# A change to a kernel

A Trainium2 kernel in Tile for eight cores. Each change is traced through the code before it is run; then its result is given, and at the end why.

## The inputs

From the reference program:

~~~python
kernel_name = 'mk_sandwich_d1_jaxref_r4_263028'
_drawn_inputs = setup_float32
def setup_float32(seed: int=0):
    np.random.seed(seed)
    _w = jnp.asarray
    def _L0_attn_setup():
        import jax, jax.numpy as jnp
        import numpy as np
        B, S, DM = (2, 512, 512)
        H, KVH, HD = (16, 4, 128)
        REP = H // KVH
        ROPE_BASE = 10000.0
        EPS = 1e-06
        def _rope_tables(seq_len, dim):
            inv_freq = 1.0 / ROPE_BASE ** (jnp.arange(0, dim, 2, dtype=jnp.float32) / dim)
            t = jnp.arange(seq_len, dtype=jnp.float32)
            freqs = jnp.outer(t, inv_freq)
            emb = jnp.concatenate([freqs, freqs], -1)
            return (jnp.cos(emb), jnp.sin(emb))
        def _rotate_half(x):
            d = x.shape[-1] // 2
            return jnp.concatenate([-x[..., d:], x[..., :d]], axis=-1)
        key = jax.random.key(0)
        k0, k1, k2, k3, k4 = jax.random.split(key, 5)
        w = lambda k, o, i: jax.random.normal(k, (o, i), jnp.float32) * (1.0 / np.sqrt(i))
        return {'x': jax.random.normal(k0, (B, S, DM), jnp.float32), 'Wq': w(k1, H * HD, DM), 'Wk': w(k2, KVH * HD, DM), 'Wv': w(k3, KVH * HD, DM), 'Wo': w(k4, DM, H * HD)}
    _L0_attn_in = _L0_attn_setup()
    def _L0_ffn_setup():
        import jax, jax.numpy as jnp
        import numpy as np
        def _sparsify_2to4(h):
            B, S, I = h.shape
            g = h.reshape(B, S, I // 4, 4)
            a = jnp.abs(g)
            _, idx = jax.lax.top_k(a, 2)
            pos = jnp.arange(4)
            mask = (pos == idx[..., 0:1]) | (pos == idx[..., 1:2])
            return (g * mask.astype(g.dtype)).reshape(B, S, I)
        key = jax.random.key(0)
        k1, k2, k3, k4 = jax.random.split(key, 4)
        B, S, H, I = (4, 512, 512, 2048)
        x = jax.random.normal(k1, (B, S, H), dtype=jnp.float32)
        w_gate = jax.random.normal(k2, (H, I), dtype=jnp.float32) / np.sqrt(H)
        w_up = jax.random.normal(k3, (H, I), dtype=jnp.float32) / np.sqrt(H)
        w_down = jax.random.normal(k4, (I, H), dtype=jnp.float32) / np.sqrt(I)
        return {'x': x, 'w_gate': w_gate, 'w_up': w_up, 'w_down': w_down}
    _L0_ffn_in = _L0_ffn_setup()
    _d = {'L0_attn_x': _L0_attn_in['x'], 'L0_attn_Wq': _L0_attn_in['Wq'], 'L0_attn_Wk': _L0_attn_in['Wk'], 'L0_attn_Wv': _L0_attn_in['Wv'], 'L0_attn_Wo': _L0_attn_in['Wo'], 'L0_ffn_w_gate': _L0_ffn_in['w_gate'], 'L0_ffn_w_up': _L0_ffn_in['w_up'], 'L0_ffn_w_down': _L0_ffn_in['w_down']}
    _x0 = _d['L0_attn_x']
    _d['L0_attn_x'] = jax.random.normal(jax.random.fold_in(jax.random.key(0), 1), (2, 1024, 512), dtype=_x0.dtype)
    del _x0
    return _d
def setup_float32(seed=0):
    import zlib
    import numpy as np
    out = dict(_drawn_inputs(seed))
    spreads = {}
    factors = {}
    for name, (base, spread) in spreads.items():
        noise = np.random.default_rng([zlib.crc32(name.encode()), seed]).standard_normal(out[name].shape)
        drawn = base * np.exp(spread * noise) if base else spread * noise
        out[name] = jnp.asarray(drawn.astype(out[name].dtype))
    for name, factor in factors.items():
        out[name] = (out[name] * factor).astype(out[name].dtype)
    return out
def setup_inputs():
    return {k: jnp.asarray(v).astype(jnp.bfloat16) for k, v in setup_float32(0).items()}
~~~

## The kernel

This version passes the check below.

~~~python
import numpy as np
import ml_dtypes
import concourse.bass as bass
from concourse import mybir
from concourse.libnrt import (
    PhysicalAddress,
    get_dma_mask_from_physical,
    logical_to_physical_core_id,
)
BF = mybir.dt.bfloat16
F32 = mybir.dt.float32
U16 = mybir.dt.uint16
ALU = mybir.AluOpType
ACTF = mybir.ActivationFunctionType
POOL = mybir.EngineType.Pool
SPE = mybir.EngineType.SP
S = 1024
D = 512
NH = 4
HD = 128
NT = 8
N_WARM = 6
HSCALE = 2.0**-40
def input_shard_spec():
    g = ("core_b", "hbm")
    return {
        "L0_attn_x": ("core_a", None, None),
        "L0_attn_Wq": (g, None),
        "L0_attn_Wk": (g, None),
        "L0_attn_Wv": (g, None),
        "L0_attn_Wo": (None, g),
    }
def _rope_tables():
    inv = 1.0 / 10000.0 ** (np.arange(0, HD, 2, dtype=np.float32) / HD)
    fr = np.outer(np.arange(S, dtype=np.float32), inv.astype(np.float32)).T
    c = np.concatenate([np.cos(fr)] * 2, 0).reshape(HD, 8, 1, 128)
    s = np.concatenate([np.sin(fr), -np.sin(fr)], 0).reshape(HD, 8, 1, 128)
    return np.concatenate([c, s], 2).astype(ml_dtypes.bfloat16)
def _arm_rank(arm):
    return arm.logical % 8, arm.logical - arm.logical % 8
def _peer(arm, rank):
    _, base = _arm_rank(arm)
    phys = logical_to_physical_core_id(base + rank, arm.node_id_4, trn_type="TRN2")
    me = int(arm) % 128
    return PhysicalAddress.from_phys(phys, node_id=arm.node_id_4), get_dma_mask_from_physical(me, phys)
def kernel(tc, ins, outs):
    nc = tc.nc
    V, A, G, SP = nc.vector, nc.scalar, nc.gpsimd, nc.sync
    x, wq, wk, wv, wo = (ins["L0_attn_" + n] for n in ("x", "Wq", "Wk", "Wv", "Wo"))
    wg, wu, wd = (ins["L0_ffn_w_" + n] for n in ("gate", "up", "down"))
    rope_d = nc.inline_tensor(_rope_tables(), name="rope")
    pid = nc.sync.partition_id()
    j_own = pid % 4
    with (
        tc.tile_pool(name="const", bufs=1) as cp,
        tc.tile_pool(name="work", bufs=2) as wp,
        tc.tile_pool(name="small", bufs=4) as sp_,
        tc.tile_pool(name="psum", bufs=1, space=bass.MemoryType.PSUM) as pp,
        tc.tile_pool(name="psum_m", bufs=3, space=bass.MemoryType.PSUM) as pm,
    ):
        XT = [cp.tile([128, 4, 4, 128], BF, name=f"xT_all{h}") for h in range(2)]
        R = [cp.tile([128, 4, D], BF, name=f"recv{h}") for h in range(2)]
        O = [cp.tile([128, 8, D], BF, name="outall0")] + [cp.tile([128, 8, D // 2], BF, name=f"outall1{c}") for c in range(2)]
        mhalf = cp.tile([128, 1], F32, name="mhalf")
        V.memset(mhalf[:], -0.5)
        ones = cp.tile([128, 128], BF, name="ones")
        idn = cp.tile([128, 128], BF, name="idn")
        V.memset(ones[:], 1.0)
        tri = cp.tile([128, 128], BF, name="tri")
        G.affine_select(tri[:], ones[:], pattern=[[1, 128]], compare_op=ALU.is_ge, fill=0.0, base=0, channel_multiplier=-1)
        G.affine_select(idn[:], ones[:], pattern=[[1, 128]], compare_op=ALU.is_equal, fill=0.0, base=0, channel_multiplier=-1)
        xs = cp.tile([128, 2, D], BF, name="xs")
        wkv_sb = cp.tile([128, 2, D], BF, name="wkv_sb")
        wq_sb = cp.tile([128, 4, D], BF, name="wq_sb")
        wo_sb = cp.tile([128, 4, D], BF, name="wo_sb")
        rope = cp.tile([128, NT, 2, 128], BF, name="rope_sb")
        xo = cp.tile([128, 2, D], BF, name="xo")
        wg_sb = cp.tile([128, 4, 2048], BF, name="wg_sb")
        wu_sb = cp.tile([128, 4, 2048], BF, name="wu_sb")
        wd_sb = cp.tile([128, 4, 4, D], BF, name="wd_sb")
        wqr = wq[:, :].rearrange("(o p) d -> p o d", p=128)
        SP.dma_start(out=xs[:, 0, :], in_=x[0, 0:128, :])
        A.dma_start(out=wq_sb[:, 0:2], in_=wqr[:, 0:2])
        SP.dma_start(out=xs[:, 1, :], in_=x[0, 128:256, :])
        A.dma_start(out=wq_sb[:, 2:4], in_=wqr[:, 2:4])
        SP.dma_start(out=xo[:, 0, :], in_=x[0, bass.ds(j_own * 128, 128), :])
        SP.dma_start(out=wkv_sb[:, 0, :], in_=wk[:, :])
        SP.dma_start(out=wkv_sb[:, 1, :], in_=wv[:, :])
        SP.dma_start(out=xo[:, 1, :], in_=x[0, bass.ds(j_own * 128 + 512, 128), :])
        SP.dma_start(out=rope[:, 0:2], in_=rope_d[:, 0:2])
        SP.dma_start(out=wo_sb[:], in_=wo[:, :].rearrange("(o p) d -> p o d", p=128))
        SP.dma_start(out=rope[:, 2:8], in_=rope_d[:, 2:8])
        def load_wd(q):
            wdr = wd[:, :].rearrange("(b p j) d -> p b j d", p=128, j=4)
            SP.dma_start(out=wd_sb[:, 2 * q : 2 * q + 2], in_=wdr[:, 2 * q : 2 * q + 2])
        def load_ffn(q):
            w, dst = ((wg, wg_sb), (wu, wu_sb))[q % 2]
            hs = slice(q // 2 * 1024, (q // 2 + 1) * 1024)
            SP.dma_start(out=dst[:, :, hs], in_=w[:, hs].rearrange("(k p) i -> p k i", p=128))
        with tc.collective(
            replica_groups=[list(range(8))],
            shared_outs=[t[:] for t in XT + R + O],
            sems=10,
        ) as cc:
            ET = mybir.EngineType
            with tc.manual_schedule(engines={ET.PE, ET.DVE, ET.Activation, ET.Pool, ET.SP}):
                _body(tc, nc, locals(), outs[0])
def _body(tc, nc, L, out):
    V, A, G, PE, SP = nc.vector, nc.scalar, nc.gpsimd, nc.tensor, nc.sync
    cp, wp, sp_, pp, pm, cc = (L[n] for n in ("cp", "wp", "sp_", "pp", "pm", "cc"))
    xs, xo, XT, R, O, idn, rope = (L[n] for n in ("xs", "xo", "XT", "R", "O", "idn", "rope"))
    wg_sb, wu_sb, wd_sb, mhalf, tri = (L[n] for n in ("wg_sb", "wu_sb", "wd_sb", "mhalf", "tri"))
    def ps(shape, dt=F32):
        return pm.tile(shape, dt, name="m", tag="m")
    def bn(src):
        st6 = sp_.tile([128, 6], F32, name="st")
        V.bn_stats(st6[:], src)
        return st6
    def aggr(st6):
        mv = sp_.tile([128, 2], F32, name="mv")
        V.bn_aggr(mv[:], st6[:])
        return mv
    def rstd(mv, eps=1e-5):
        r = sp_.tile([128, 1], F32, name="rstd")
        ve = sp_.tile([128, 1], F32, name="ve")
        V.tensor_scalar(ve[:], mv[:, 1:2], eps, None, op0=ALU.add)
        G.tensor_tensor(r[:], ve[:], mhalf[:], op=ALU.pow)
        return mv, r
    def small():
        return sp_.tile([128, 1], F32, name="sm", bufs=12)
    def aggr1(name, st6):
        m = cp.tile([128, 2], F32, name=name)
        V.bn_aggr(m[:], st6[:])
        return m
    def rstd1(m):
        r = sp_.tile([128, 1], F32, name="rstd")
        V.tensor_scalar(m[:, 1:2], m[:, 1:2], 1e-5, None, op0=ALU.add)
        G.tensor_tensor(r[:], m[:, 1:2], mhalf[:], op=ALU.pow)
        return m, r
    def apply(src, mr):
        mv, r = mr
        xn = wp.tile([128, D], BF, name="xn")
        V.tensor_scalar(xn[:], src, mv[:, 0:1], r[:], op0=ALU.subtract, op1=ALU.mult)
        return xn
    def transposes(p, src):
        for k in range(4):
            PE.transpose(p[:, k, :], src[:, k * 128 : (k + 1) * 128], idn[:])
    def wtrans(name, src, copy, tag=None):
        dst = cp.tile([128, 4, 128], BF, name=name)
        p = pp.tile([128, 4, 128], BF, name="wt", tag=tag) if tag else ps([128, 4, 128], BF)
        transposes(p, src)
        copy(dst[:], p[:])
        return dst
    def wtrans_o(o, copy):
        p = ps([128, 4, 128], BF)
        transposes(p, L["wo_sb"][:, o, :])
        copy(woT[:, :, o, :], p[:])
    wqT = [None] * 4
    woT = cp.tile([128, 4, 4, 128], BF, name="woT")
    xk = [cp.tile([128, 4, 128], BF, name=f"xk{i}") for i in range(2)]
    xw = [cp.tile([128, 4, 128], BF, name=f"xw{h}") for h in range(2)]
    xT = xk + [XT[0][:, 2], XT[0][:, 3]] + [XT[1][:, j] for j in range(4)]
    raw = [cp.tile([128, 6 * 128 + 1], BF, name=f"raw{i}") for i in range(3)]
    for t in raw:
        V.memset(t[:, 768:769], 1.0)
    f = [cp.tile([128, 5, 128], BF, name=f"f{i}") for i in range(2)]
    part = [cp.tile([128, 4, D], BF, name=f"part{h}") for h in range(2)]
    S_ps = pp.tile([128, 129], F32, name="S_ps", tag="acc")
    st = {}
    def xpose(xn, dst, copy=A.copy):
        p = ps([128, 4, 128], BF)
        transposes(p, xn)
        copy(dst, p[:])
    def send_x(h):
        for arm in tc.SwitchCoreId([POOL], n=256):
            me, _ = _arm_rank(arm)
            tr = []
            for j in range(4):
                pa, mask = _peer(arm, me // 4 * 4 + j)
                tr.append(
                    bass.RemoteDMATransfer(
                        dma_engine_mask=0xF << (4 * j) & mask,
                        srcs=[xw[h][:].rearrange("p k t -> p (k t)")],
                        dsts=[bass.Dst(XT[h][:, me % 4].rearrange("p k t -> p (k t)"), rid=pa.rid, pnc=pa.pnc, write_sem=cc.sems[6 + h].sem)],
                        alu_op=bass.HOSTGEN_ALU_COPY,
                    )
                )
            cc.remote_dma_fused(tr)
    def wait_x(h):
        cc.wait_inc(cc.sems[6 + h], 16, acquire=[XT[h][:]])
    def s_kk(i):
        if i < NT - 1:
            p = ps([128, 128], BF)
            PE.transpose(p[:], f[i % 2][:, 4, :], idn[:])
            kk = wp.tile([128, 128], BF, name="kk")
            A.copy(kk[:], p[:])
            st["kk", i] = kk
    def s_proj_q(i):
        s_q_mm(i)
        s_q_evac(i)
    def s_q_mm(i):
        p = pp.tile([128, 512], F32, name="psA", tag="psA")
        for o in range(4):
            for k in range(4):
                PE.matmul(p[:, o * 128 : (o + 1) * 128], lhsT=wqT[o][:, k, :], rhs=xT[i][:, k, :], start=k == 0, stop=k == 3)
        st["q", i] = p
    def s_q_evac(i):
        A.copy(raw[i % 3][:, 0:512], st["q", i][:])
    def s_proj_k(i):
        p = pp.tile([128, 512], F32, name="psB", tag="psB")
        st["kv", i] = p
        for k in range(4):
            PE.matmul(p[:, 0:128], lhsT=wkT[:, k, :], rhs=xT[i][:, k, :], start=k == 0, stop=k == 3)
    def s_proj_v(i):
        p = st["kv", i]
        for k in range(4):
            PE.matmul(p[:, 128:256], lhsT=xT[i][:, k, :], rhs=wvT[:, k, :], start=k == 0, stop=k == 3)
    def s_kv_evac(i):
        A.copy(raw[i % 3][:, 512:768], st["kv", i][:, 0:256])
    def s_rope(i):
        run(*rope_steps(i))
    def rope_steps(i, first=V):
        q = raw[i % 3][:, 0:640].rearrange("p (o t) -> p o t", t=128)
        bc = lambda n, lo, hi: rope[lo:hi, i, n, :].unsqueeze(1).to_broadcast([hi - lo, 5, 128])
        a = wp.tile([128, 5, 128], BF, name="ra")
        b = wp.tile([128, 5, 128], BF, name="rb")
        r = wp.tile([128, 5, 128], BF, name="rr")
        st["r", i] = r
        return [
            lambda: first.tensor_tensor(a[:], q, bc(0, 0, 128), op=ALU.mult),
            lambda: V.tensor_tensor(b[0:64], q[64:128], bc(1, 64, 128), op=ALU.mult),
            lambda: V.tensor_tensor(b[64:128], q[0:64], bc(1, 0, 64), op=ALU.mult),
            lambda: V.tensor_tensor(r[:], a[:], b[:], op=ALU.add),
        ]
    def s_exp(i):
        e = wp.tile([128, 5, 128], BF, name="re")
        A.activation(e[:], st["r", i][:], ACTF.Exp)
        st["e", i] = e
    def s_lin(i):
        rl = wp.tile([128, 5, 128], BF, name="rl")
        V.tensor_scalar(rl[:], st["r", i][:], 0.0, 1.0, op0=ALU.max, op1=ALU.add)
        st["rl", i] = rl
    def s_feat(i):
        V.tensor_tensor(f[i % 2][:], st["e", i][:], st["rl", i][:], op=ALU.min)
    def s_score(i, on_dve=False, masks=True):
        t = f[i % 2]
        p = ps([128, 4, 128])
        PE.matmul(p[:], lhsT=t[:, 4, :], rhs=t[:, 0:4, :], start=True, stop=True)
        st["sc", i] = []
        if on_dve:
            for h in range(2):
                sc = wp.tile([128, 2, 128], BF, name=f"sc{h}")
                V.tensor_tensor(sc[:], p[:, 2 * h : 2 * h + 2, :], tri[:].unsqueeze(1).to_broadcast([128, 2, 128]), op=ALU.mult)
                st["sc", i].append(sc)
            return
        st["sps"] = p
        for h in range(2):
            s_mask(i, h, s_evac(h)) if masks else None
    def s_evac(h):
        s_raw = wp.tile([128, 2, 128], BF, name="s_raw")
        A.copy(s_raw[:], st["sps"][:, 2 * h : 2 * h + 2, :])
        return s_raw
    def s_mask(i, h, s_raw):
        sc = wp.tile([128, 2, 128], BF, name=f"sc{h}")
        G.affine_select(sc[:], s_raw[:], pattern=[[0, 2], [1, 128]], compare_op=ALU.is_ge, fill=0.0, base=0, channel_multiplier=-1)
        st["sc", i].append(sc)
    def s_av(i, hs=range(4)):
        v = raw[i % 3][:, 640:769]
        if hs[0] == 0:
            st["ndt"] = pp.tile([128, 2, 512], F32, name="wide", tag="wide")
        nd = st["ndt"]
        for h in hs:
            o = nd[:, h // 2, (h % 2) * 129 : (h % 2 + 1) * 129]
            if i > 0:
                PE.matmul(o, lhsT=f[i % 2][:, h, :], rhs=st["S", i - 1][:], start=True, stop=False)
            PE.matmul(o, lhsT=st["sc", i][h // 2][:, h % 2, :], rhs=v, start=i == 0, stop=True)
        st["nd", i] = nd[:, :, 0:258].rearrange("p a (b e) -> p a b e", e=129)
    def s_state(i):
        if i < NT - 1:
            PE.matmul(S_ps[:], lhsT=st["kk", i][:], rhs=raw[i % 3][:, 640:769], start=i == 0, stop=i == NT - 2, skip_group_check=True)
            Sb = wp.tile([128, 129], BF, name="S_sb")
            st["S", i] = Sb
            A.copy(Sb[:], S_ps[:])
    def s_den(i):
        rd = sp_.tile([128, 2, 2, 1], F32, name="rd")
        st["rd", i] = rd
        V.tensor_scalar(rd[:], st["nd", i][:, :, :, 128:129], 1e-6, None, op0=ALU.add)
    def s_recip(i):
        rd = st["rd", i]
        V.reciprocal(rd[:], rd[:])
    def s_on(i):
        on = wp.tile([128, 2, 2, 128], BF, name="on")
        V.tensor_tensor(on[:], st["nd", i][:, :, :, 0:128], st["rd", i][:].to_broadcast([128, 2, 2, 128]), op=ALU.mult)
        st["on", i] = on
    def s_on_act(i, heads=range(2)):
        if heads[0] == 0:
            st["on", i] = wp.tile([128, 2, 2, 128], BF, name="on")
        on, nd, rd = st["on", i], st["nd", i], st["rd", i]
        for a in heads:
            for b in range(2):
                A.activation(on[:, a, b, :], nd[:, a, b, 0:128], ACTF.Copy, scale=rd[:, a, b, :])
    def s_on_split(i):
        on = wp.tile([128, 2, 2, 128], BF, name="on")
        nd, rd = st["nd", i], st["rd", i]
        st["on", i] = on
        V.tensor_tensor(on[:, 0], nd[:, 0, :, 0:128], rd[:, 0].to_broadcast([128, 2, 128]), op=ALU.mult)
        for b in range(2):
            A.activation(on[:, 1, b, :], nd[:, 1, b, 0:128], ACTF.Copy, scale=rd[:, 1, b, :])
    def s_oT(i):
        oT = wp.tile([128, 4, 128], BF, name="oT")
        p = ps([128, 4, 128], BF)
        transposes(p, st["on", i][:].rearrange("p a b e -> p (a b e)"))
        A.copy(oT[:], p[:])
        st["oT", i] = oT
    def s_wo(i):
        s_wo_mm(i)
        s_wo_more(i, range(2, 4))
        s_part(i)
    def s_wo_mm(i, tag=None):
        y = pp.tile([128, D], F32, name=f"yo_{tag}", tag=tag) if tag else ps([128, D])
        st["yo", i] = y
        s_wo_more(i, range(2))
    def s_wo_more(i, hbs):
        y = st["yo", i]
        for hb in hbs:
            PE.matmul(y[:], lhsT=st["oT", i][:, hb, :], rhs=woT[:, hb, :, :].rearrange("p o c -> p (o c)"), start=hb == 0, stop=hb == 3)
    def s_part(i):
        A.copy(part[i // 4][:, i % 4, :], st["yo", i][:])
    def send_part(h, tiles):
        for arm in tc.SwitchCoreId([POOL], n=256):
            me, _ = _arm_rank(arm)
            tr = []
            for j in tiles:
                pa, mask = _peer(arm, me // 4 * 4 + j)
                assert mask == 0xFFFF
                tr.append(
                    bass.RemoteDMATransfer(
                        dma_engine_mask=mask if len(tiles) == 1 else 0xFF << (8 * (j % 2)) & mask,
                        srcs=[part[h][:, j, :]],
                        dsts=[bass.Dst(R[h][:, me % 4, :], rid=pa.rid, pnc=pa.pnc, write_sem=cc.sems[h].sem)],
                        alu_op=bass.HOSTGEN_ALU_COPY,
                    )
                )
            cc.remote_dma_fused(tr)
    def wait_part(h):
        for arm in tc.SwitchCoreId([POOL], n=256):
            me, _ = _arm_rank(arm)
            cc.wait_inc(cc.sems[h], 32 if me % 4 < 2 else 64, acquire=[R[h][:]])
    x2 = [cp.tile([128, D], F32, name=f"x2_{u}") for u in range(2)]
    x2T = [cp.tile([128, 4, 128], BF, name=f"x2T{u}") for u in range(2)]
    xoc = [cp.tile([128, D], F32, name=f"xoc{u}") for u in range(2)]
    pre = {}
    def u_xoc(u):
        G.tensor_scalar(xoc[u][:], xo[:, u, :], pre[u][:, 0:1], -1.0, op0=ALU.subtract, op1=ALU.mult)
    def u_sum(u):
        y = ps([128, D]) if u else pp.tile([128, D], F32, name="y0", tag="psB")
        for j in range(4):
            PE.matmul(y[:], lhsT=idn[:], rhs=R[u][:, j, :], start=j == 0, stop=j == 3)
        st["y", u] = y
    def u_stat(u):
        run(*stat_steps(u))
    def stat_steps(u):
        st6 = sp_.tile([128, 6], F32, name="st")
        mv = sp_.tile([128, 2], F32, name="mv")
        r = sp_.tile([128, 1], F32, name="rstd")
        ve = sp_.tile([128, 1], F32, name="ve")
        st["ly", u] = mv, r
        return [
            lambda: V.bn_stats(st6[:], st["y", u][:]),
            lambda: V.bn_aggr(mv[:], st6[:]),
            lambda: V.tensor_scalar(ve[:], mv[:, 1:2], 1e-5, None, op0=ALU.add),
            lambda: G.tensor_tensor(r[:], ve[:], mhalf[:], op=ALU.pow),
        ]
    def u_cov(u):
        junk = wp.tile([128, D], BF, name="junk", bufs=1)
        c = small()
        V.scalar_tensor_tensor(junk[:], st["y", u][:], 2.0 / D, xoc[u][:], op0=ALU.mult, op1=ALU.mult, accum_out=c[:])
        st["cov", u] = c
    def u_z1(u):
        (mv, r), c, mvx = st["ly", u], st["cov", u], pre[u]
        a, ve, r2, mr_, w = (small() for _ in range(5))
        st["z", u] = None, mr_, r2, w
        return [
            lambda: V.scalar_tensor_tensor(a[:], mv[:, 1:2], r[:], c[:], op0=ALU.mult, op1=ALU.subtract),
            lambda: V.tensor_tensor(mr_[:], mv[:, 0:1], r[:], op=ALU.mult),
            lambda: V.scalar_tensor_tensor(ve[:], a[:], r[:], mvx[:, 1:2], op0=ALU.mult, op1=ALU.add),
            lambda: G.tensor_tensor(r2[:], ve[:], mhalf[:], op=ALU.pow),
            lambda: V.tensor_tensor(w[:], mvx[:, 0:1], mr_[:], op=ALU.subtract),
        ]
    def u_z2(u):
        _, mr_, r2, w = st["z", u]
        (mv, r) = st["ly", u]
        z = wp.tile([128, D], F32, name="z")
        V.scalar_tensor_tensor(z[:], st["y", u][:], r[:], xoc[u][:], op0=ALU.mult, op1=ALU.subtract)
        st["z", u] = z, mr_, r2, w
    def u_xn(u):
        z, mr_, r2, w = st["z", u]
        xn = wp.tile([128, D], BF, name="xn")
        V.tensor_scalar(xn[:], z[:], mr_[:], r2[:], op0=ALU.subtract, op1=ALU.mult)
        st["xn2", u] = xn
    def u_T(u):
        z, mr_, r2, w = st["z", u]
        p = ps([128, 4, 128], BF)
        transposes(p, st["xn2", u])
        A.copy(x2T[u][:], p[:])
    def u_x2(u):
        z, mr_, r2, w = st["z", u]
        A.activation(x2[u][:], z[:], ACTF.Identity, bias=w[:])
    def u_gate(u, b):
        if b % 2 == 0 and (u, b) != (0, 0):
            gu = [ps([128, 512])[:], ps([128, 512])[:]]
        else:
            gu = [pp.tile([128, 512], F32, name=n, tag=n)[:] for n in ("psA", "psB")]
        st["gu", u, b] = gu
        u_gu(u, b, 0, wg_sb)
    def u_up(u, b):
        u_gu(u, b, 1, wu_sb)
    def u_gu_half(u, b, half):
        if half == 0:
            st["gu", u, b] = [pp.tile([128, 512], F32, name=n, tag=n)[:] for n in ("psA", "psB")]
        u_gu(u, b, 0, wg_sb, (range(1), range(1, 4))[half])
    def block_halves(u, b):
        if b % 2:
            g, *ups = [pp.tile([128, 512], F32, name=n, tag=n)[:] for n in ("psA", "psB")] + [ps([128, 256])[:]]
        else:
            g, *ups = ps([128, 512])[:], ps([128, 256])[:], pp.tile([128, 256], F32, name="uw", tag="wide")[:]
        st["gu", u, b] = g, ups
        u_gu(u, b, 0, wg_sb)
        u_sg(u, b)
        for h in range(2):
            for j in (2 * h, 2 * h + 1):
                for k in range(4):
                    PE.matmul(ups[h][:, (j % 2) * 128 : (j % 2 + 1) * 128], lhsT=wu_sb[:, k, bass.ds(b * 512 + j, 128, step=4)], rhs=x2T[u][:, k, :], start=k == 0, stop=k == 3)
            A.activation(st["act", u, b][1][:, h * 256 : (h + 1) * 256], ups[h][:, 0:256], ACTF.Copy, scale=HSCALE)
    def acts(u, *bs):
        sg, ub = (wp.tile([128, len(bs), 512], BF, name=f"{n}{len(bs)}", bufs=3 - len(bs)) for n in ("sg", "ub"))
        for i, b in enumerate(bs):
            st["act", u, b] = sg[:, i], ub[:, i]
        st["act", u, bs] = sg, ub
    def u_sg(u, b):
        A.activation(st["act", u, b][0], st["gu", u, b][0], ACTF.Silu)
    def u_ub(u, b):
        A.activation(st["act", u, b][1], st["gu", u, b][1], ACTF.Copy, scale=HSCALE)
    def block(u, b):
        u_gate(u, b)
        u_sg(u, b)
        u_up(u, b)
        u_ub(u, b)
    def u_gu(u, b, n, w, js=range(4)):
        for j in js:
            for k in range(4):
                PE.matmul(st["gu", u, b][n][:, j * 128 : (j + 1) * 128], lhsT=w[:, k, bass.ds(b * 512 + j, 128, step=4)], rhs=x2T[u][:, k, :], start=k == 0, stop=k == 3)
    def sel(u, *bs, last=(V,)):
        n = len(bs)
        sh = [128, n, 4, 128]
        hm = wp.tile(sh, BF, name=f"hm{n}")
        hh, m = (wp.tile(sh, BF, name=f"{t}{n}", bufs=3 - n) for t in ("hh", "mask"))
        key = wp.tile(sh, U16, name=f"key{n}", bufs=3 - n)
        hi, lo = (wp.tile([128, n, 2, 128], U16, name=f"{t}{n}", bufs=3 - n) for t in ("hi", "lo"))
        t1, t2, t3 = (wp.tile([128, n, 1, 128], U16, name=f"{t}{n}", bufs=3 - n) for t in ("t1", "t2", "t3"))
        sg, ub = st["act", u, bs]
        direct = u == 1 and bs[0] >= 2
        for i, b in enumerate(bs):
            st["hm", u, b] = hm[:, i]
        hb = hh[:].bitcast(U16)
        flat = lambda t: t[:].rearrange("p b e -> p (b e)")
        rank = lambda j: V.tensor_scalar(key[:, :, j, :], hb[:, :, j, :], 2, 3 - j, op0=ALU.logical_shift_left, op1=ALU.bitwise_or)
        hf = hh[:].rearrange("p b j t -> p (b j t)")
        def half(h):
            c = slice(h * 256, (h + 1) * 256)
            V.tensor_tensor(hf[:, c], flat(ub)[:, c], flat(sg)[:, c], op=ALU.mult)
        if direct:
            head = [lambda: half(0), lambda: rank(0), lambda: rank(1), lambda: half(1), lambda: rank(2), lambda: rank(3)]
        else:
            head = [lambda: V.tensor_tensor(hf, flat(ub), flat(sg), op=ALU.mult), lambda: rank(0), lambda: rank(2), lambda: rank(1), lambda: rank(3)]
        return head + [
            lambda: V.tensor_tensor(hi[:], key[:, :, 0:2, :], key[:, :, 2:4, :], op=ALU.max),
            lambda: V.tensor_tensor(lo[:], key[:, :, 0:2, :], key[:, :, 2:4, :], op=ALU.min),
            lambda: V.tensor_tensor(t1[:], hi[:, :, 0:1, :], hi[:, :, 1:2, :], op=ALU.min),
            lambda: V.tensor_tensor(t2[:], lo[:, :, 0:1, :], lo[:, :, 1:2, :], op=ALU.max),
            lambda: V.tensor_tensor(t3[:], t1[:], t2[:], op=ALU.max),
            lambda: V.tensor_tensor(m[:], key[:], t3[:].to_broadcast(sh), op=ALU.is_ge),
        ] + [
            lambda i=i, e=e, js=js: e.tensor_tensor(hm[:, i, js], hh[:, i, js], m[:, i, js], op=ALU.mult)
            for i, es in enumerate(last)
            for e, js in (zip(es, (slice(0, 2), slice(2, 4))) if isinstance(es, tuple) else ((es, slice(0, 4)),))
        ]
    def run(*steps):
        for f_ in steps:
            f_()
    def u_down(u, b, js=range(4)):
        if b == 0:
            st["d", u] = [ps([128, D // 2]), pp.tile([128, D // 2], F32, name="d1", tag="wide")] if u else [pp.tile([128, D], F32, name="d0", tag="acc")]
        n = D // len(st["d", u])
        for i, d in enumerate(st["d", u]):
            for j in js:
                PE.matmul(d[:], lhsT=st["hm", u, b][:, j, :], rhs=wd_sb[:, b, j, i * n : (i + 1) * n], start=b == 0 and j == 0, stop=b == 3 and j == 3)
    def ln4(u, fold=False):
        ds = st["d", u]
        n = D // len(ds)
        b6 = sp_.tile([128, len(ds), 6], F32, name=f"b6{u}")
        mv = sp_.tile([128, 2], F32, name="mv")
        nm, ve, r = small(), small(), small()
        dc = wp.tile([128, D], F32, name="dc", bufs=1)
        o = [cp.tile([128, n], BF, name=f"o{u}{i}") for i in range(len(ds))]
        st["o", u] = o
        def center():
            for i, d in enumerate(ds):
                A.activation(dc[:, i * n : (i + 1) * n], d[:], ACTF.Identity, bias=nm[:], scale=r[:] if fold else 1.0)
        steps = [lambda i=i, d=d: V.bn_stats(b6[:, i, :], d[:]) for i, d in enumerate(ds)]
        steps += [
            lambda: V.bn_aggr(mv[:], b6[:].rearrange("p n s -> p (n s)")),
            lambda: V.tensor_scalar(ve[:], mv[:, 1:2], 1e-5 * HSCALE**2, None, op0=ALU.add),
            lambda: G.tensor_tensor(r[:], ve[:], mhalf[:], op=ALU.pow),
        ]
        if fold:
            steps.append(lambda: V.scalar_tensor_tensor(nm[:], mv[:, 0:1], -1.0, r[:], op0=ALU.mult, op1=ALU.mult))
            last = lambda: G.tensor_tensor(o[0][:], dc[:], x2[u][:], op=ALU.add)
        else:
            steps.append(lambda: V.tensor_scalar(nm[:], mv[:, 0:1], -1.0, None, op0=ALU.mult))
            def last():
                for i in range(len(ds)):
                    c = slice(i * n, (i + 1) * n)
                    V.scalar_tensor_tensor(o[i][:], dc[:, c], r[:], x2[u][:, c], op0=ALU.mult, op1=ALU.add)
        return steps, center, last
    PIECES = [[(0, 2, 3)], [(1, 4, 5), (2, 8, 9)]]
    def u_out(u):
        for arm in tc.SwitchCoreId([POOL], n=256):
            me, _ = _arm_rank(arm)
            pa, mask = _peer(arm, 0)
            for (t, *sem), o in zip(PIECES[u], st["o", u]):
                cc.remote_dma_fused(
                    [
                        bass.RemoteDMATransfer(
                            dma_engine_mask=mask,
                            srcs=[o[:]],
                            dsts=[bass.Dst(O[t][:, me, :], rid=pa.rid, pnc=pa.pnc, write_sem=cc.sems[sem[me // 4]].sem)],
                            alu_op=bass.HOSTGEN_ALU_COPY,
                        )
                    ]
                )
    def u_store(u):
        n = D // len(PIECES[u])
        for arm in tc.SwitchCoreId([POOL, SPE, mybir.EngineType.Activation], n=256):
            me, _ = _arm_rank(arm)
            if me == 0:
                for c, (t, *sem) in enumerate(PIECES[u]):
                    for b, e in enumerate((SP, A)):
                        cc.wait_inc(cc.sems[sem[b]], (64, 32)[b], acquire=[O[t][:, 4 * b : 4 * b + 4, :]])
                        e.dma_start(
                            out=out[b, u * 512 : (u + 1) * 512, c * n : (c + 1) * n].rearrange("(j p) d -> p j d", p=128),
                            in_=O[t][:, 4 * b : 4 * b + 4, :],
                        )
    warm = cp.tile([128, 512], BF, name="warm")
    V.memset(warm[:], 0.0)
    def keep_warm(n):
        p = pp.tile([128, 512], F32, name="warm_ps", tag="psA")
        for _ in range(n):
            PE.matmul(p[:], lhsT=warm[:, 0:128], rhs=warm[:], start=True, stop=True)
    keep_warm(N_WARM)
    wq_sb, wkv_sb = L["wq_sb"], L["wkv_sb"]
    mr0 = rstd1(aggr1("mv0", bn(xs[:, 0, :])))
    b1 = bn(xs[:, 1, :])
    wqT[0] = wtrans("wqT0", wq_sb[:, 0, :], A.copy)
    xn0 = apply(xs[:, 0, :], mr0)
    wqT[1] = wtrans("wqT1", wq_sb[:, 1, :], A.copy)
    mr1 = rstd1(aggr1("mv1", b1))
    bw = bn(xo[:, 0, :])
    xpose(xn0, xk[0][:])
    wqT[2] = wtrans("wqT2", wq_sb[:, 2, :], V.tensor_copy)
    pre[0] = aggr1("mvw0", bw)
    mw0 = rstd1(pre[0])
    xn1 = apply(xs[:, 1, :], mr1)
    wqT[3] = wtrans("wqT3", wq_sb[:, 3, :], A.copy)
    wkT = wtrans("wkT", wkv_sb[:, 0, :], A.copy, "wide")
    wvT = wtrans("wvT", wkv_sb[:, 1, :], V.tensor_copy, "psB")
    xw0 = apply(xo[:, 0, :], mw0)
    b1 = bn(xo[:, 1, :])
    def load_ffn(qs):
        for q in qs:
            G.memset((wg_sb, wu_sb)[q % 2][0:1, 0, q // 2 * 1024 : q // 2 * 1024 + 1], 0.0)
        for q in qs:
            L["load_ffn"](q)
    s_proj_q(0)
    s_proj_k(0)
    xpose(xw0, xw[0][:], V.tensor_copy)
    send_x(0)
    s_proj_v(0)
    s_kv_evac(0)
    xpose(xn1, xk[1][:])
    wtrans_o(0, A.copy)
    load_ffn((0,))
    for i in range(6):
        if i >= 2:
            s_den(i - 2)
            s_recip(i - 2)
        if i == 2:
            s_on(0)
        if i >= 1:
            s_feat(i - 1)
        if i == 1:
            wait_x(0)
        if i in (1, 2):
            s_proj_k(i + 1)
            s_proj_v(i + 1)
            s_kv_evac(i + 1)
        if i == 2:
            s_q_mm(3)
        if i >= 1:
            s_score(i - 1)
            s_kk(i - 1)
        if i == 0:
            s_proj_k(1)
            s_proj_v(1)
        if i not in (1, 2):
            s_kv_evac(i + 1)
        if i == 0:
            wtrans_o(1, A.copy)
        if i >= 2:
            if i > 2:
                s_on(i - 2)
            if i > 2:
                s_q_mm(i + 1)
            s_oT(i - 2)
            if i == 2:
                wait_x(1)
            s_proj_k(i + 2)
            s_proj_v(i + 2)
            if i == 2:
                wtrans_o(3, A.copy)
        if i == 0:
            rs = rope_steps(0)
            run(rs[0])
            pre[1] = aggr1("mvw1", b1)
            run(rs[1])
            mw1 = rstd1(pre[1])
            run(*rs[2:])
        else:
            s_rope(i)
        s_lin(i)
        if i == 0:
            xw1 = apply(xo[:, 1, :], mw1)
        if i == 1:
            s_proj_q(2)
        s_exp(i)
        if i >= 2:
            s_q_evac(i + 1)
        if i == 0:
            s_proj_q(1)
        if i == 0:
            xpose(xw1, xw[1][:])
            send_x(1)
            load_ffn((1, 2, 3))
        if i == 1:
            s_av(0)
            s_state(0)
            wtrans_o(2, A.copy)
        if i == 5:
            s_wo(3)
            send_part(0, (3,))
        if i >= 2:
            s_av(i - 1)
            s_state(i - 1)
        if 2 <= i < 5:
            s_wo(i - 2)
        if i in (2, 3):
            u_xoc(i - 2)
        if i == 3:
            send_part(0, (0, 1))
        if i == 4:
            send_part(0, (2,))
        if i == 5:
            for q in range(2):
                G.memset(wd_sb[0:1, 2 * q, 0, 0:1], 0.0)
                L["load_wd"](q)
    s_feat(5)
    rs = rope_steps(6)
    run(*rs[:2])
    s_score(5)
    s_kk(5)
    s_den(4)
    run(rs[2])
    s_recip(4)
    s_kv_evac(7)
    s_proj_q(7)
    s_on(4)
    run(rs[3])
    s_exp(6)
    s_av(5)
    s_state(5)
    s_oT(4)
    s_lin(6)
    rs = rope_steps(7, G)
    run(*rs[:2])
    s_den(5)
    s_feat(6)
    s_recip(5)
    run(rs[2])
    s_on_act(5, [0])
    wait_part(0)
    u_sum(0)
    s_score(6, masks=False)
    s_raw = [s_evac(0), s_evac(1)]
    s_on_act(5, [1])
    ly = stat_steps(0)
    run(ly[0])
    run(rs[3])
    run(*ly[1:3])
    s_mask(6, 0, s_raw[0])
    s_mask(6, 1, s_raw[1])
    run(ly[3])
    s_wo_mm(4, "psA")
    s_wo_more(4, range(2, 4))
    s_exp(7)
    s_oT(5)
    s_kk(6)
    s_av(6)
    s_state(6)
    s_part(4)
    u_cov(0)
    s_lin(7)
    zs = u_z1(0)
    run(*zs[:3])
    u_z2(0)
    s_den(6)
    run(*zs[3:])
    s_recip(6)
    u_xn(0)
    s_feat(7)
    s_wo_mm(5)
    s_wo_more(5, range(2, 4))
    s_part(5)
    u_T(0)
    warm_act = sp_.tile([128, 1], F32, name="warm_act")
    A.activation(warm_act[:], mhalf[:], ACTF.Silu)
    s_on(6)
    s_score(7, on_dve=True)
    send_part(1, (0, 1))
    acts(0, 0)
    u_gate(0, 0)
    s_oT(6)
    u_sg(0, 0)
    u_up(0, 0)
    s_av(7)
    u_ub(0, 0)
    s_wo(6)
    send_part(1, (2,))
    s_den(7)
    s_recip(7)
    s_on(7)
    acts(0, 1)
    u_gu_half(0, 1, 0)
    s_oT(7)
    u_gu_half(0, 1, 1)
    s_wo(7)
    send_part(1, (3,))
    u_sg(0, 1)
    run(*sel(0, 0))
    u_up(0, 1)
    u_ub(0, 1)
    acts(0, 2, 3)
    wait_part(1)
    block(0, 2)
    u_sum(1)
    s1, ly = sel(0, 1, last=(G,)), stat_steps(1)
    run(*s1, *ly)
    u_cov(1)
    zs = u_z1(1)
    run(*zs)
    u_z2(1)
    u_xn(1)
    block(0, 3)
    u_down(0, 0)
    u_down(0, 1, range(2))
    u_T(1)
    u_down(0, 1, range(2, 4))
    run(*sel(0, 2, 3, last=(V, G)))
    acts(1, 0)
    block(1, 0)
    acts(1, 1)
    block(1, 1)
    s4, s5 = sel(1, 0, last=(G,)), sel(1, 1, last=(G,))
    run(*s4[:9])
    u_x2(0)
    u_x2(1)
    u_down(0, 2)
    u_down(0, 3)
    l4, center, last = ln4(0, fold=True)
    acts(1, 2)
    block_halves(1, 2)
    s6 = sel(1, 2, last=((G, G),))
    run(*s4[9:], *s5[:6], l4[0], s5[6], l4[1], s5[7], l4[2], s5[8], l4[3], s5[9], s6[0], l4[4], s5[10], s5[11], s6[3], s6[1], s6[2], *s6[4:8])
    center()
    run(last)
    u_out(0)
    acts(1, 3)
    block_halves(1, 3)
    s7 = sel(1, 3, last=((V, V),))
    run(*s6[8:10], s7[0], s6[10], s7[1], s7[2], *s6[11:], *s7[3:])
    u_store(0)
    for b in range(4):
        u_down(1, b)
    l4, center, last = ln4(1)
    run(*l4)
    center()
    run(last)
    u_out(1)
    u_store(1)
~~~

## The check

Each version is built for the chip and then run in the instruction-level simulator with its race detector on. The run must end, and the outputs must be finite and agree with the reference within bounds. A version can fail by a data race, a semaphore race, a deadlock, NaN or inf, wrong values, a read of memory that it has not written, or a refusal by the build. The simulator fills memory that was never written with NaN and refuses most reads of bytes that still belong to an earlier tile. Tile gives a tile its slot at its first write; tiles of one tag take their slots in the order in which the code first writes them, while other ready work may be reordered; a deadlock over slots is found when the kernel is built.

## Change 1, to the kernel above

~~~diff
--- before.py
+++ after.py
@@ -510,8 +510,8 @@
         steps = [lambda i=i, d=d: V.bn_stats(b6[:, i, :], d[:]) for i, d in enumerate(ds)]
         steps += [
             lambda: V.bn_aggr(mv[:], b6[:].rearrange("p n s -> p (n s)")),
-            lambda: V.tensor_scalar(ve[:], mv[:, 1:2], 1e-5 * HSCALE**2, None, op0=ALU.add),
-            lambda: G.tensor_tensor(r[:], ve[:], mhalf[:], op=ALU.pow),
+            lambda: None,
+            lambda: G.scalar_tensor_tensor(r[:], mv[:, 1:2], 1e-5 * HSCALE**2, mhalf[:], op0=ALU.add, op1=ALU.pow),
         ]
         if fold:
             steps.append(lambda: V.scalar_tensor_tensor(nm[:], mv[:, 0:1], -1.0, r[:], op0=ALU.mult, op1=ALU.mult))
~~~

### Trace

1. The diff has one hunk, inside `ln4`.
 - `steps` entry V add, `V.tensor_scalar(ve[:], mv[:, 1:2], ...)`, becomes `lambda: None`. The tile `ve`, tag `sm`, is still requested but never written.
 - The entry after it changes from `G.tensor_tensor(r, ve, mhalf, pow)` to `G.scalar_tensor_tensor(r, mv[:, 1:2], 1e-5*HSCALE**2, mhalf, add, pow)`. It touches `r`, `mv` and `mhalf`, all F32 with one column on 128 partitions in SBUF. No PSUM bank, hand-written semaphore or new pool tag is involved.

2. Do the indices of `l4` still match? With u = 0, `ds` is one tile, so `steps` is bn_stats, bn_aggr, None, pow, nm: indices 0 to 4. The caller names `l4[0]` to `l4[4]`. With u = 1 there are two bn_stats, and `run(*l4)` takes all six. `run` does `f_()` and ignores the result, so a function returning None is harmless. The placeholder keeps every index.

3. Who writes what the new instruction reads? `mv` is written whole by `V.bn_aggr(mv[:], b6...)`, which is index 1 for u = 0 and index 2 for u = 1, before the G entry in both. `mhalf` is set by `V.memset(mhalf[:], -0.5)` at the start. Nothing writes column 1 of `mv` afterwards inside `ln4`, so G sees the raw variance.

4. Is V to G ordered now that `ve` is gone? The dependency on `mv` is tracked per tile access, and Tile emits the wait from bn_aggr to the G instruction. `r` feeds V's `nm` when folded, or `last` when not, and also `center` as `scale=r[:]` for u = 0. Those edges are unchanged. There is no manual semaphore here.

5. Can slots deadlock? `ve` in `ln4` is never written, and a slot is given at first write, so it takes none of the twelve `sm` slots; `nm` and `r` are written as before. `mv`, of tag `mv` with four buffers, gains G as a reader. Later `mv` tiles: the one from `ln4(1)` follows on V, and G's read for u = 0 precedes it by a long way. The G order is unchanged: the pow still stands at `l4[3]`, between `s5[8]` and `s5[9]`. No cycle is formed.

6. Values: `HSCALE` is 2^-40, so the constant is 1e-5 × 2^-80, about 8.3e-30. That is a normal fp32 number (minimum about 1.2e-38). (var + eps) then pow -0.5 gives (add, then pow), the same order as the two old instructions. With `op0=ALU.add` on the scalar and `op1=ALU.pow` against `mhalf`, the first result is the base and -0.5 the exponent. This agrees with the old `tensor_tensor(r, ve, mhalf, pow)`. The variance is of order 2^-80, about 1e-24, so the power is about 1e12 and finite.

7. Is the instruction legal on its engine? All operands are SBUF, so the Pool ban on PSUM does not apply. All start at partition 0, so the start-partition comparison for `scalar_tensor_tensor` is met. What remains is the opcode on Pool. Printed Pool compute uses are `memset`, `affine_select`, `tensor_scalar` and `tensor_tensor`; every printed `scalar_tensor_tensor` is on V. The Trainium skill's GPSIMD page names `tensor_tensor`, `memset`, `tensor_copy`, `iota` and reductions, and does not say that the fused scalar and tensor form runs there.

8. Does the surrounding code bear on that? The fold branch spends an extra V instruction on `nm` and gives `center` the scale, so that `last` on G is a plain `G.tensor_tensor(o[0][:], dc[:], x2[u][:], op=ALU.add)`. The unfolded branch performs multiply and add in one `V.scalar_tensor_tensor`. Likewise each eps add before a Pool pow is a separate V instruction: `rstd1`, `stat_steps`, and the old `ln4`. This is consistent with Pool lacking the fused form, though speed could also explain it. The matter stays open on the printed lines.

9. Weighing: indices, data, order, slots and values all hold. The only serious exposure is the new opcode and engine pair, a two-operator instruction moved to Pool, which would be met at build time before anything runs. Nothing printed establishes its support, and the code's shape leans against it. The forecast is a refusal by the build, with a pass as the close alternative.

Verdict before the run: the build refuses it (chance of passing: 42 in 100).

### Result

The version was refused by the build.

~~~text
ValueError: I-4034: Engine Pool is invalid for TensorScalarPtr instruction. Must be DVE. A scalar_tensor_tensor runs only on the Vector engine (DVE), and the compiler refuses the program. Use nc.vector.scalar_tensor_tensor
~~~

## Trying a fix

Steps 7 and 9 found this: I-4034, "Engine Pool is invalid for TensorScalarPtr", names the single `G.scalar_tensor_tensor` in `ln4`. The exponent is constant, so a two-operator `G.tensor_scalar`, the form in `u_xoc`, keeps add and pow fused on Pool. No other printed line repeats the slip.

~~~diff
--- before.py
+++ after.py
@@ -512,5 +512,5 @@
             lambda: V.bn_aggr(mv[:], b6[:].rearrange("p n s -> p (n s)")),
             lambda: None,
-            lambda: G.scalar_tensor_tensor(r[:], mv[:, 1:2], 1e-5 * HSCALE**2, mhalf[:], op0=ALU.add, op1=ALU.pow),
+            lambda: G.tensor_scalar(r[:], mv[:, 1:2], 1e-5 * HSCALE**2, -0.5, op0=ALU.add, op1=ALU.pow),
         ]
         if fold:
~~~

The refused opcode is gone, and `u_xoc` already builds `G.tensor_scalar` with two operators. The immediate -0.5 equals every element of `mhalf`, so the values stay. Indices, slots and the edges from `mv` to `r` are unchanged. The new risk is `ALU.pow` with an immediate exponent on Pool, which every printed line does through `tensor_tensor`; a second refusal there is possible but less likely than a pass. Chance of passing: 79 in 100.

The patched version was refused by the build.

~~~text
AssertionError: tensor_scalar on nc.gpsimd: op0=add and op1=pow must each be one of bypass, add, subtract, mult, max, min, is_equal, is_gt, is_ge, is_le, is_lt, the Pool engine's TENSOR_SCALAR op set (neuron-cc: NCC_IXCG966 "Instruction engine check failed (Pool)"; a bit-vector op pair is a Vector-engine-only form there, NCC_IBIR766). not_equal and the bit-vector ops run on nc.vector.tensor_scalar; divide, pow, mod and abs_max on neither engine's tensor_scalar
~~~

### A second try, on top of the first

The first try's cause was right and I-4034 is gone, but its patch fell short: it brought its own refusal. The assertion says that `tensor_scalar` on `nc.gpsimd` got `op0=add` and `op1=pow`, and that `pow` is outside Pool's set and on neither engine's `tensor_scalar`. That set holds `add`, so only the second operator of the patched line in `ln4` is at fault. The only printed form of `pow` is `G.tensor_tensor` against `mhalf`, which has no place for the constant. A repair has to supply `var + eps` in a tile before it. `ve` is still requested there, so a `G.tensor_scalar` with the add alone can fill it. Both go in the one lambda, which keeps the add off the Vector engine and `l4[0]` to `l4[4]` in place.

~~~diff
--- before.py
+++ after.py
@@ -512,5 +512,5 @@
             lambda: V.bn_aggr(mv[:], b6[:].rearrange("p n s -> p (n s)")),
             lambda: None,
-            lambda: G.tensor_scalar(r[:], mv[:, 1:2], 1e-5 * HSCALE**2, -0.5, op0=ALU.add, op1=ALU.pow),
+            lambda: (G.tensor_scalar(ve[:], mv[:, 1:2], 1e-5 * HSCALE**2, None, op0=ALU.add), G.tensor_tensor(r[:], ve[:], mhalf[:], op=ALU.pow)),
         ]
         if fold:
~~~

Pool's `tensor_scalar` set contains `add`, and the `tensor_tensor` with `pow` is the line of the passing kernel. Tile orders the read of `ve` after its write. `ve` takes an `sm` slot again, first written before `r`'s reader and `nm`, in the same order among `sm` tiles as in the passing kernel. The remaining risk is a Pool add with `None` as its second scalar, not printed on that engine, and it is small. Chance of passing: 93 in 100.

The patched version passed the check.

The run confirms that the build takes a Pool `tensor_scalar` with the add alone, and that order and values hold in the simulator; the patched version was not run on a chip. The patch cures the fault. It keeps the eps add off Vector but gives up the single fused instruction, for two on Pool. The `lambda: None` entry could hold the add instead; no run tested that.

## Why change 1 failed

The rule comes from the build's message: a `scalar_tensor_tensor` runs only on the Vector engine. Before the change the add and the power were two plain instructions on two engines, so the fused form never reached Pool.

The first try showed a second rule, also from a message: a `tensor_scalar` cannot hold a power on either engine. Pool's own set for that form includes the add, so the two operations have to be separate there.

On a chip. The build refuses this version, so no program exists and nothing reaches a chip.

The trace in hindsight. Step 7 decided it: it saw that "every printed `scalar_tensor_tensor` is on V" and left the engine pair open. The first message settles that doubt.

One statement in step 8 is false: the fold branch spends no extra Vector instruction on `nm`, since the unfolded branch also computes `nm` in one, `V.tensor_scalar(nm[:], mv[:, 0:1], -1.0, None, op0=ALU.mult)`. The hint from the separate eps adds does not depend on it. The second message gives those adds a further reason: a `tensor_scalar` cannot hold the add and the power together on either engine.

Steps 2 to 6, on indices, order, slots and values, were not run for the failing version, since the build stopped first. The patched version ran and passed with the same indices and the same arithmetic, but it writes `ve` again, so step 5's point that `ve` takes no slot was not tested. The choice of a refusal rested partly on inference from the code's shape.

To carry over. When a change fuses two instructions or moves one to another engine, check that the exact instruction form, with its operators, exists on that engine: here `scalar_tensor_tensor` is taken on Vector only, and `pow` is refused in a `tensor_scalar`, though Pool accepts `tensor_tensor` with `pow`.
